# A change to a kernel

A Trainium2 kernel in raw Bass. Each change is traced through the code before it is run; then its result is given, and at the end why.

## The inputs

From the reference program:

~~~python
kernel_name = 'mk_recurrent_d1_jaxref_r8_11203b'
_drawn_inputs = setup_inputs
def setup_inputs(seed: int=0):
    np.random.seed(seed)
    _w = jnp.asarray
    def _L0_attn_setup():
        import jax, jax.numpy as jnp
        import numpy as np
        B, S, E, H = (2, 256, 512, 32)
        D = E // H
        ROPE_BASE = 10000.0
        MASK_VAL = -66504.0
        def _rope(x, cos, sin):
            x1, x2 = jnp.split(x, 2, axis=-1)
            return jnp.concatenate([x1 * cos - x2 * sin, x2 * cos + x1 * sin], axis=-1)
        key = jax.random.key(seed)
        k1, k2, k3, k4, k5 = jax.random.split(key, 5)
        return {'hidden_states': jax.random.normal(k1, (B, S, E), dtype=jnp.float32), 'qkv_w': jax.random.normal(k2, (E, 3 * E), dtype=jnp.float32) * 0.02, 'qkv_b': jax.random.normal(k3, (3 * E,), dtype=jnp.float32) * 0.02, 'out_w': jax.random.normal(k4, (E, E), dtype=jnp.float32) * 0.02, 'out_b': jax.random.normal(k5, (E,), dtype=jnp.float32) * 0.02}
    _L0_attn_in = _L0_attn_setup()
    def _L0_ffn_setup():
        import jax, jax.numpy as jnp
        import numpy as np
        LORA_SCALE = 16.0 / jnp.sqrt(16.0)
        TOP_K = 2
        key = jax.random.key(seed)
        k1, k2, k3, k4 = jax.random.split(key, 4)
        B_, S, D, O, E, R = (4, 256, 512, 512, 4, 16)
        x = jax.random.normal(k1, (B_, S, D), dtype=jnp.float32)
        router_w = jax.random.normal(k2, (E, D), dtype=jnp.float32) * 0.02
        A = jax.random.normal(k3, (E, R, D), dtype=jnp.float32) * 0.02
        B = jax.random.normal(k4, (O,), dtype=jnp.float32)
        B = jax.random.normal(k4, (E, O, R), dtype=jnp.float32) * 0.02
        return {'x': x, 'router_w': router_w, 'A': A, 'B': B}
    _L0_ffn_in = _L0_ffn_setup()
    _d = {'L0_attn_hidden_states': _L0_attn_in['hidden_states'], 'L0_attn_qkv_w': _L0_attn_in['qkv_w'], 'L0_attn_qkv_b': _L0_attn_in['qkv_b'], 'L0_attn_out_w': _L0_attn_in['out_w'], 'L0_attn_out_b': _L0_attn_in['out_b'], 'L0_ffn_router_w': _L0_ffn_in['router_w'], 'L0_ffn_A': _L0_ffn_in['A'], 'L0_ffn_B': _L0_ffn_in['B']}
    _x0 = _d['L0_attn_hidden_states']
    _d['L0_attn_hidden_states'] = jax.random.normal(jax.random.fold_in(jax.random.key(seed), 1), (4, 256, 512), dtype=_x0.dtype)
    del _x0
    return _d
def setup_inputs(seed=0):
    import zlib
    import numpy as np
    out = dict(_drawn_inputs(seed))
    spreads = {}
    factors = {'L0_attn_qkv_w': 8.0,
     'L0_attn_qkv_b': 8.0,
     'L0_attn_out_w': 8.0,
     'L0_attn_out_b': 33.827,
     'L0_ffn_router_w': 8.0,
     'L0_ffn_A': 8.0,
     'L0_ffn_B': 8.0}
    for name, (base, spread) in spreads.items():
        noise = np.random.default_rng([zlib.crc32(name.encode()), seed]).standard_normal(out[name].shape)
        drawn = base * np.exp(spread * noise) if base else spread * noise
        out[name] = jnp.asarray(drawn.astype(out[name].dtype))
    for name, factor in factors.items():
        out[name] = (out[name] * factor).astype(out[name].dtype)
    return out
~~~

## The kernel

This version passes the check below. Parts that the changes do not touch are left out, as marked.

~~~python
from contextlib import ExitStack
import concourse.bass as bass
from concourse import mybir
from concourse.alu_op_type import AluOpType as ALU
F32 = mybir.dt.float32
F32R = mybir.dt.float32r
BF16 = mybir.dt.bfloat16
ACT = mybir.ActivationFunctionType
AX = mybir.AxisListType
P = 128
# ... lines 11 to 75 stand in the diff
    H, D = 32, 16
    HALF = D // 2
    NE, R = 4, 16
    ER = NE * R
    NT = S // P
    KC = E // P
    NU = H // 4
    NG = NU // 2
    SCALE = 1.0 / D ** 0.5
    LORA_SCALE = 16.0 / 16.0 ** 0.5
    EPS = 1e-5
    WC = w_all.shape[1]
    VCUT = 18
    COLS = [(0, E), (E, 2 * E), (2 * E, 2 * E + VCUT * D), (2 * E + VCUT * D, WC)]
    MID = (H - VCUT) * D
    MASK_ID = 163.0
# ... lines 92 to 103 stand in the diff
        def psum(name):
            return ctx.enter_context(nc.psum_tensor(name, [P, 512], F32))
        def sem(name):
            return ctx.enter_context(nc.semaphore(name))
        xs = sb("xs", [P, NB * NT, E])
        xn = sb("xn", [P, NT, E])
        ctx_n = xn
        x_hi = sb("x_hi", [P, NT, KC, P], F32R)
        x_lo = sb("x_lo", [P, NT, KC, P], F32R)
        w_hi = sb("w_hi", [P, KC, WC], F32R)
        w_lo = sb("w_lo", [P, KC, WC], F32R)
        wo_hi = sb("wo_hi", [P, KC, E], F32R)
        wo_lo = sb("wo_lo", [P, KC, E], F32R)
        bias_rows = sb("bias_rows", [2, WC + E], F32R)
        ones_rows = sb("ones_rows", [2, P], F32R)
        minus_row = sb("minus_row", [2, 1])
        expert_out = sb("expert_out", [ER, E])
# ... lines 121 to 126 left out
        stack = sb("stack", [P, 2, H, S], BF16)
        v_ones = sb("v_ones", [P, 2, NT, H, D + 1])
        probs = sb("probs", [P, 6, 512])
        o_t = sb("o_t", [P, NU, S])
        ctx_hi = sb("ctx_hi", [P, KC, P], F32R)
        ctx_lo = sb("ctx_lo", [P, KC, P], F32R)
        fin = sb("fin", [P, 2, E])
        ident = sb("ident", [P, P])
        ident_b = sb("ident_b", [P, P], BF16)
        mask_id = sb("mask_id", [P, P], BF16)
        tri_row = sb("tri_row", [P, P], BF16)
        tri_col = sb("tri_col", [P, P], BF16)
# ... lines 139 to 141 left out
        ln_rs = sb("ln_rs", [P, NT, 1])
        neg_half = sb("neg_half", [P, NT, 1])
        mx = sb("mx", [P, 2, NT, 8])
# ... lines 145 to 151 stand in the diff
        g_eq = sb("g_eq", [P, NT, NE, NE])
        g_rank = sb("g_rank", [P, NT, NE])
        g_max = sb("g_max", [P, NT, 1])
# ... lines 155 to 157 left out
        gm_t = sb("gm_t", [ER, S])
        w_raw = stack[:, :, :, :].rearrange("p a h s -> p (a h s)").bitcast(F32)
        wo_raw = probs[:, :, :].rearrange("p a n -> p (a n)")[:, 0:KC * E].rearrange("p (k n) -> p k n", k=KC)
        bias_raw = qk_rot[0:2, :, :, :].rearrange("p a b n -> p (a b n)")
        bias_hi = o_t[0:2, :, :].rearrange("p a n -> p (a n)")
        w_at, at = [], 0
        for c0, c1 in ((0, E), (E, 2 * E), (2 * E, WC)):
            w_at.append((c0, c1, w_raw[:, at:at + KC * (c1 - c0)].rearrange("p (k n) -> p k n", k=KC)))
# ... lines 166 to 173 stand in the diff
        ident_ready, masks_ready, v_ones_ready = sem("ident_ready"), sem("masks_ready"), sem("v_ones_ready")
        stack_ones = sem("stack_ones")
        w_hi_done, w_lo_done = sem("w_hi_done"), sem("w_lo_done")
        bias_step = sem("bias_step")
        dve_step = sem("dve_step")
# ... lines 179 to 186 stand in the diff
        row_full, row_max = sem("row_full"), sem("row_max")
        mp_ready, m_copied = sem("mp_ready"), sem("m_copied")
        m_in = [sem("m_in0"), sem("m_in1")]
        t_full, exp_done = sem("t_full"), sem("exp_done")
        o_full, o_copied = sem("o_full"), sem("o_copied")
        o_zeroed = sem("o_zeroed")
        ch_ready = sem("ch_ready")
        gate_dl, gate_exp, gm_ready = sem("gate_dl"), sem("gate_exp"), sem("gm_ready")
# ... lines 195 to 211 stand in the diff
            x_v = x.rearrange("b (t p) e -> b p t e", p=P)
            w_v = w_all.rearrange("(k p) n -> p k n", p=P)
            sp.dma_start(xs[:, 0:NT, :], x_v[0]).then_inc(x_in[0], 16)
            for i, (c0, c1, raw) in enumerate(w_at):
                sp.dma_start(raw, w_v[:, :, c0:c1]).then_inc(w_in[i], 16)
# ... lines 217 to 219 left out
            for b in range(1, NB):
                sp.dma_start(xs[:, b * NT:(b + 1) * NT, :], x_v[b]).then_inc(x_in[b], 16)
            for step in ORDER:
                kind = step[0]
                if kind == "stack":
                    _, b, u = step
# ... lines 226 to 228 left out
                    if b:
                        sp.wait_ge(t_full, 3 * (NU * (b - 1) + u + 1))
# ... lines 231 to 238 stand in the diff
            for q in stored:
                sp.wait_ge(q, 16 * (NB * NT // 2))
        @block.gpsimd
        def _(pool):
            n = [0]
            def link(ins):
                n[0] += 1
                ins.then_inc(pool_step, 1)
                pool.wait_ge(pool_step, n[0])
            def masked(tile, value, op, step, mult):
                link(pool.memset(tile[:, :], value))
                return pool.affine_select(out=tile[:, :], in_=tile[:, :], compare_op=op, fill=0.0, base=0,
                                          pattern=[[step, tile.shape[1]]], channel_multiplier=mult)
            link(pool.memset(neg_half[:, :, :], -0.5))
            masked(ident, 1.0, ALU.is_equal, -1, 1).then_inc(ident_ready, 1)
            pool.memset(ones_rows[:, :].bitcast(F32), 1.0).then_inc(bias_step, 1)
            link(pool.memset(minus_row[:, :], -1.0))
            pool.affine_select(out=minus_row[:, :], in_=minus_row[:, :], compare_op=ALU.is_gt, fill=0.0, base=0,
                               pattern=[[1, 1]], channel_multiplier=1).then_inc(bias_step, 1)
            masked(ident_b, 1.0, ALU.is_equal, -1, 1).then_inc(masks_ready, 1)
            masked(mask_id, MASK_ID, ALU.is_equal, -1, 1).then_inc(masks_ready, 1)
            masked(tri_row, MASK_TRI, ALU.is_gt, -1, 1).then_inc(masks_ready, 1)
            masked(tri_col, MASK_TRI, ALU.is_gt, 1, -1).then_inc(masks_ready, 1)
            pool.memset(v_ones[:, :, :, :, D:D + 1].rearrange("p a t h d -> p (a t h) d"), 1.0).then_inc(v_ones_ready, 1)
            for step in ORDER:
                kind = step[0]
                if kind == "ln_stats":
# ... lines 266 to 283 stand in the diff
        @block.scalar
        def _(act):
# ... lines 286 to 289 left out
            def weights_hi(i):
                c0, c1, raw = w_at[i]
                act.wait_ge(w_in[i], 16)
                nc.scalar.activation(w_hi[:, :, c0:c1], raw, ACT.Copy).then_inc(w_hi_done, 1)
            weights_hi(0)
            act.wait_ge(bias_in, 32)
# ... lines 296 to 302 stand in the diff
                    nc.scalar.activation(wo_hi[:, :, :], wo_raw, ACT.Copy).then_inc(w_hi_done, 1)
                if kind == "xt":
# ... lines 305 to 311 stand in the diff
                    _, b, t, w = step
                    wait_misc_full(act, step)
                    if b and nth[step] % 4 == 0:
                        for u in range(NU):
                            act.wait_ge(stack_in[u], 96 * b)
# ... lines 317 to 324 stand in the diff
                    elif b == 0:
                        act.wait_ge(v_ones_ready, 1)
                    h0, h1 = (0, VCUT) if c == 2 else (VCUT, H)
                    cols = (h1 - h0) * D
                    if c == 3:
                        nc.scalar.activation(ar[:, b % 2, t, :], misc(step)[:, cols:cols + ER + NE],
                                             ACT.Copy).then_inc(ar_v_ready, 1)
                    nc.scalar.activation(v_ones[:, b % 2, t, h0:h1, 0:D],
                                         misc(step)[:, 0:cols].rearrange("p (h d) -> p h d", d=D),
                                         ACT.Copy).then_inc(misc_freed(step), 1)
                if kind == "mt":
                    s = step[1]
                    b, g = s // NG, s % NG
# ... lines 338 to 340 left out
                    nc.scalar.activation(m_rows[:, s % 2, :], misc(step)[0:24, 0:P].bitcast(BF16),
                                         ACT.Copy).then_inc(misc_freed(step), 1)
                    wait_misc_read(act, step)
                    if b:
# ... lines 345 to 360 stand in the diff
                    act.wait_ge(o_full, U + 1)
                    if b:
# ... lines 363 to 375 stand in the diff
                    b = step[1]
                    act.wait_ge(gate_dl, b + 1)
                    nc.scalar.activation(g_exp[:, :, :], g_exp[:, :, :], ACT.Exp).then_inc(gate_exp, 1)
                if kind == "delta":
                    _, b, t = step
# ... lines 381 to 384 left out
                    nc.scalar.activation(fin[:, f % 2, :], misc(step)[:, :], ACT.Tanh,
                                         scale=0.5).then_inc(tanh_done, 1)
        @block.vector
        def _(dve):
            n = [0]
            def link(ins):
                n[0] += 1
                ins.then_inc(dve_step, 1)
                dve.wait_ge(dve_step, n[0])
            def weights_lo(i):
                c0, c1, raw = w_at[i]
                dve.wait_ge(w_hi_done, i + 1)
                dve.tensor_tensor(w_lo[:, :, c0:c1], raw, w_hi[:, :, c0:c1].bitcast(F32),
                                  ALU.subtract).then_inc(w_lo_done, 1)
            link(dve.memset(before[:, :, :], 0.0))
            for e in range(1, NE):
# ... lines 401 to 412 stand in the diff
                        last = dve.scalar_tensor_tensor(bias_rows[:, o:o + c1 - c0], bias_hi[:, c0:c1],
                                                        minus_row[:, 0:1], bias_raw[:, c0:c1], ALU.mult, ALU.add)
                    last.then_inc(bias_step, 1)
                    weights_lo(1)
# ... lines 417 to 423 stand in the diff
                if kind == "ln_stats":
                    b = step[1]
# ... lines 426 to 428 left out
                    link(last)
                    for t in range(NT):
                        dve.bn_aggr(ln_mv[:, t, :], ln_st[:, t, :]).then_inc(stats_ready, 1)
                if kind == "ln_apply":
# ... lines 433 to 437 left out
                if kind == "xt":
                    _, b, t = step
# ... lines 440 to 447 stand in the diff
                        dve.wait_ge(rope_done, r - 1)
                    q = misc(step)[:, :].rearrange("p (h d) -> p h d", d=D)
                    dve.tensor_tensor(qk_rot[:, t, w, :].rearrange("p (h d) -> p h d", d=D), q,
                                      cos_t[:, t:t + 1, :].broadcast_to([P, H, D]), ALU.mult)
                    dve.tensor_tensor(
                        rope_sin_part[:, r % 2, :].rearrange("p (h a d) -> p h a d", a=2, d=HALF),
                        misc(step)[:, :].rearrange("p (h a d) -> p h a d", a=2, d=HALF)[:, :, ::-1, :],
                        sin_t[:, t, :].rearrange("p (a d) -> p a d", a=2).unsqueeze(1).broadcast_to([P, H, 2, HALF]),
                        ALU.mult).then_inc(misc_freed(step), 1)
                if kind == "qkt":
                    _, b, t, w = step
                    r = nth[step]
# ... lines 460 to 464 left out
                    dve.tensor_tensor(rest, misc(step)[:, :].rearrange("p (g n) -> p g n", g=4), pw[:, 0, :, :],
                                      ALU.subtract).then_inc(misc_freed(step), 1)
                    wait_misc_read(dve, step)
# ... lines 468 to 486 stand in the diff
                    if s >= 2:
                        wait_misc_full(dve, ("mt", s - 2))
                    m, mp = mx[:, s % 2, :, :], m_parts[:, s % 2, :, :, :]
                    link(dve.tensor_scalar(mp[:, :, 0, :], m, -1.0, None, ALU.mult))
                    link(dve.scalar_tensor_tensor(m_rest[:, :, :], m, -1.0, mp[:, :, 0, :], ALU.mult, ALU.subtract))
                    link(dve.tensor_copy(mp[:, :, 1, :], m_rest[:, :, :]))
                    dve.tensor_tensor(mp[:, :, 2, :], m_rest[:, :, :], mp[:, :, 1, :],
                                      ALU.subtract).then_inc(mp_ready, 1)
                if kind == "otok":
# ... lines 496 to 505 stand in the diff
                    dve.wait_ge(ch_ready, nth[step] + 1)
                    dve.tensor_tensor(ctx_lo[:, :, :], misc(step)[:, :].rearrange("p (k n) -> p k n", k=KC),
                                      ctx_hi[:, :, :].bitcast(F32), ALU.subtract).then_inc(misc_freed(step), 1)
                if kind == "gate_a":
# ... lines 510 to 512 left out
                    for t in range(NT):
                        of_j = lg[:, t:t + 1, :].broadcast_to([P, NE, NE])
                        of_e = lg[:, t, :].unsqueeze(2).broadcast_to([P, NE, NE])
                        dve.tensor_tensor(g_gt[:, t, :, :], of_j, of_e, ALU.is_gt)
                        last = dve.tensor_tensor(g_eq[:, t, :, :], of_j, of_e, ALU.is_equal)
                    link(last)
                    for t in range(NT):
                        last = dve.tensor_tensor(g_eq[:, t, :, :], g_eq[:, t, :, :], before[:, :, :], ALU.mult)
                    link(last)
# ... lines 522 to 526 left out
                if kind == "gate_b":
# ... lines 528 to 531 left out
                    link(dve.tensor_reduce(g_sum[:, :, :], g_exp[:, :, :], AX.X, ALU.add))
                    link(dve.reciprocal(g_sum[:, :, :], g_sum[:, :, :]))
                    link(dve.scalar_tensor_tensor(g_exp[:, :, :], g_exp[:, :, :], LORA_SCALE,
                                                  g_sum[:, :, :].broadcast_to([P, NT, NE]), ALU.mult, ALU.mult))
                    for t in range(NT):
                        last = dve.tensor_tensor(gm[:, t, :].rearrange("p (e r) -> p e r", r=R),
                                                 ar[:, b % 2, t, 0:ER].rearrange("p (e r) -> p e r", r=R),
                                                 g_exp[:, t, :].unsqueeze(2).broadcast_to([P, NE, R]), ALU.mult)
                    last.then_inc(gm_ready, 1)
                if kind == "gmt":
                    wait_misc_full(dve, step)
                    dve.tensor_copy(gm_t[:, :], misc(step)[0:ER, 0:S]).then_inc(misc_freed(step), 1)
                if kind == "delta":
                    _, b, t = step
                    f = NT * b + t
# ... lines 547 to 554 stand in the diff
                    dve.scalar_tensor_tensor(fin[:, f % 2, :], fin[:, f % 2, :], 0.5, misc(step)[:, :], ALU.mult,
# ... lines 556 to 571 stand in the diff
                    if b == 0 and t == 0:
                        pe.wait_ge(ident_ready, 1)
# ... lines 574 to 645 stand in the diff
                    pe.wait_ge(exp_done, 3 * U + 3)
# ... lines 647 to 664 stand in the diff
                if kind == "otok":
                    _, b, half, t = step
                    pe.wait_ge(o_copied, NU * b + 4 * half + 4)
# ... lines 668 to 674 stand in the diff
                        wait_misc_read(pe, ("otok", b, half, t))
# ... lines 676 to 701 stand in the diff
    import concourse.bacc as bacc
    from concourse.bass_utils import run_bass_kernel_spmd
    x = np.ascontiguousarray(L0_attn_hidden_states)
    NB, S, E = x.shape
    H, D = 32, 16
    w_all = np.concatenate([L0_attn_qkv_w, np.transpose(L0_ffn_A.reshape(-1, E)), np.transpose(L0_ffn_router_w)], axis=1)
    bias = np.concatenate([L0_attn_qkv_b, L0_attn_out_b])[None, :]
    w_out = L0_attn_out_w.reshape(4, 8, D, E).transpose(1, 0, 2, 3).reshape(E, E)
    experts_b = np.transpose(L0_ffn_B, (0, 2, 1)).reshape(-1, E)
    half = D // 2
    inv_freq = (1.0 / np.float32(10000.0) ** (np.arange(half, dtype=np.float32) / np.float32(half))).astype(np.float32)
    ang = np.arange(S, dtype=np.float32)[:, None] * inv_freq[None, :]
# ... lines 714 to 725 left out
~~~

## The check

Each version is built for the chip and then run in the instruction-level simulator with its race detector on. The run must end, and the outputs must be finite and agree with the reference within bounds. A version can fail by a data race, a semaphore race, a deadlock, NaN or inf, wrong values, a read of memory that it has not written, or a refusal by the build. The simulator fills memory that was never written with NaN and refuses most reads of bytes that still belong to an earlier tile.

## Change 1, to the kernel above

~~~diff
--- before.py
+++ after.py
@@ -11,65 +11,73 @@
 MASK = -66504.0
 def plan(NB, NU):
     NG = NU // 2
-    order = [("ln_stats", 0), ("ln_apply", 0), ("xt", 0, 0), ("xt", 0, 1)]
-    order += [("proj", 0, t, w) for w in range(2) for t in range(2)]
-    order += [("qkt", 0, t, w) for w in range(2) for t in range(2)]
-    order += [("stack", 0, u) for u in range(NU)]
-    order += [("proj", 0, t, c) for t in range(2) for c in (2, 3)]
+    COST = {"row": 4, "tt": 4, "pv": 9, "mt": 1, "xt": 4, "proj": 7, "qkt": 4, "otok": 4, "ctxt": 4, "gmt": 2,
+            "delta": 9, "wo": 7}
+    def proj(b, t, c):
+        return [("proj", b, t, c, k) for k in range(4)]
+    def wo(b, t):
+        return [("wo", b, t, k) for k in range(4)]
+    def attention(s):
+        rows = [("row", 6 * s + i) for i in range(6)] if s < NB * NG else [None] * 6
+        cols = [("tt", 6 * (s - 1) + i) for i in range(6)] if 1 <= s <= NB * NG else [None] * 6
+        A = 2 * s - 2
+        pvs = [[("pv", U), ("ov", U)] if 0 <= U < NB * NU else [] for U in (A - 1, A)]
+        split, mt = ([("msplit", s)], [("mt", s)]) if s < NB * NG else ([], [])
+        r, c = [[x] if x else [] for x in rows], [[x] if x else [] for x in cols]
+        return (r[0] + c[0] + r[1] + c[1] + r[2] + c[2] + r[3] + pvs[0] + r[4] + c[3] + r[5] + c[4] + split + c[5]
+                + mt + pvs[1])
     def fill(b, g):
         n, last, out = b + 1, b - 1, []
-        if g == 0:
-            if n < NB:
-                out += [("ln_stats", n), ("ln_apply", n), ("xt", n, 0), ("xt", n, 1)]
-                out += [("proj", n, 0, 0), ("proj", n, 1, 0), ("proj", n, 0, 1)]
-            if 0 < b < NB:
-                out += [("stack", b, NU - 2), ("stack", b, NU - 1)]
+        if g == 0 and n < NB:
+            out += [("ln_stats", n), ("ln_apply", n), ("xt", n, 0), ("xt", n, 1)]
+            out += proj(n, 0, 0) + proj(n, 1, 0) + proj(n, 0, 1)
+        if g == 0 and 0 < b < NB:
+            out += [("stack", b, NU - 2), ("stack", b, NU - 1)]
         if g == 1:
             if last >= 0:
-                out += [("otok", last, h, t) for h in range(2) for t in range(2)]
-                out += [("gate_a", last)]
+                out += [("otok", last, 0, 0), ("otok", last, 0, 1)]
             if n < NB:
-                out += [("proj", n, 1, 1)]
-                out += [("qkt", n, t, w) for w in range(2) for t in range(2)]
-                out += [("stack", n, 0), ("stack", n, 1), ("proj", n, 0, 2)]
-            if last >= 0:
-                out += [("gate_b", last), ("gmt", last)]
+                out += proj(n, 1, 1)
+            if n < NB:
+                for w in range(2):
+                    for t in range(2):
+                        out += [("qkt", n, t, w)]
+                out += [("stack", n, 0), ("stack", n, 1)] + proj(n, 0, 2)
         if g == 2:
             if last >= 0:
-                out += [("ctxt", last, 0), ("delta", last, 0), ("wo", last, 0)]
+                out += [("otok", last, 1, 0), ("otok", last, 1, 1), ("delta", last, 0)]
             if n < NB:
-                out += [("proj", n, 0, 3), ("proj", n, 1, 2), ("stack", n, 2), ("stack", n, 3)]
+                out += proj(n, 0, 3)
+            if last >= 0:
+                out += [("ctxt", last, 0)]
+            if n < NB:
+                out += proj(n, 1, 2) + [("stack", n, 2), ("stack", n, 3)]
+            if last >= 0:
+                out += wo(last, 0)
         if g == 3:
             if last >= 0:
-                out += [("ctxt", last, 1), ("delta", last, 1), ("wo", last, 1)]
+                out += [("ctxt", last, 1), ("delta", last, 1)]
             if n < NB:
-                out += [("proj", n, 1, 3), ("stack", n, 4), ("stack", n, 5)]
+                out += proj(n, 1, 3) + [("stack", n, 4), ("stack", n, 5)]
+            if last >= 0:
+                out += wo(last, 1)
+            if b < NB:
+                out += [("gate_a", b), ("gate_b", b), ("gmt", b)]
         return out
+    order = [("ln_stats", 0), ("ln_apply", 0), ("xt", 0, 0), ("xt", 0, 1)]
+    order += proj(0, 0, 0) + proj(0, 1, 0) + proj(0, 0, 1) + [("qkt", 0, 0, 0)] + proj(0, 1, 1)
+    order += [("qkt", 0, 1, 0), ("qkt", 0, 0, 1), ("qkt", 0, 1, 1)]
+    order += [("stack", 0, u) for u in range(NU)]
+    order += proj(0, 0, 2) + proj(0, 1, 2) + proj(0, 0, 3) + proj(0, 1, 3)
     for s in range(NB * NG + NG):
-        b, g = s // NG, s % NG
-        main = []
-        if s < NB * NG:
-            main += [("row", 2 * s)]
-        if 1 <= s <= NB * NG:
-            main += [("tt", 2 * s - 2)]
-        if s < NB * NG:
-            main += [("row", 2 * s + 1)]
-        if 1 <= s <= NB * NG:
-            main += [("pv", 2 * s - 2), ("tt", 2 * s - 1), ("ov", 2 * s - 2), ("pv", 2 * s - 1)]
-        if s < NB * NG:
-            main += [("msplit", s)]
-        if 1 <= s <= NB * NG:
-            main += [("ov", 2 * s - 1)]
-        if s < NB * NG:
-            main += [("mt", s)]
-        more = fill(b, g)
-        done = 0
-        for i, m in enumerate(main):
-            order.append(m)
-            upto = len(more) * (i + 1) // len(main)
-            order += more[done:upto]
-            done = upto
-        order += more[done:]
+        lists = [attention(s), fill(s // NG, s % NG)]
+        whole = [max(1, sum(COST.get(x[0], 0) for x in part)) for part in lists]
+        done = [0, 0]
+        while lists[0] or lists[1]:
+            i = 0 if lists[0] and (not lists[1] or done[0] * whole[1] <= done[1] * whole[0]) else 1
+            step = lists[i].pop(0)
+            done[i] += COST.get(step[0], 0)
+            order.append(step)
     return order
 def bass_attention_times_silu_lora(nc, x, w_all, bias, w_out, experts_b, rope_cos, rope_sin, out):
     NB, S, E = x.shape
@@ -92,12 +100,16 @@
     MASK_TRI = MASK / SCALE / MASK_ID
     assert NT == 2 and WC == 3 * E + ER + NE and MASK_TRI == -1632.0
     ORDER = plan(NB, NU)
-    nth, seen, misc_no = {}, {}, {}
+    nth, seen, misc_no, banked = {}, {}, {}, 0
     for step in ORDER:
         nth[step] = seen.get(step[0], 0)
         seen[step[0]] = nth[step] + 1
-        if step[0] in ("xt", "proj", "qkt", "otok", "ctxt", "gmt", "delta", "wo", "mt"):
-            misc_no[step] = len(misc_no)
+        first = step[0] not in ("proj", "wo") or step[-1] == 0
+        if step[0] in ("xt", "proj", "qkt", "otok", "ctxt", "gmt", "delta", "wo", "mt") and first:
+            misc_no[step] = banked
+            banked += 1
+        elif not first:
+            misc_no[step] = misc_no[step[:-1] + (0,)]
     with ExitStack() as ctx:
         def sb(name, shape, dt=F32):
             return ctx.enter_context(nc.sbuf_tensor(name, shape, dt))
@@ -145,7 +157,8 @@
         m_parts = sb("m_parts", [P, 2, NT, 3, 8], BF16)
         m_rest = sb("m_rest", [P, NT, 8])
         m_rows = sb("m_rows", [24, 2, S], BF16)
-        rsum = sb("rsum", [P, 2, 16])
+        NMISC = 3
+        rsum = sb("rsum", [P, NMISC, 16])
         ar = sb("ar", [P, 2, NT, ER + NE])
         before = sb("before", [P, NE, NE])
         g_gt = sb("g_gt", [P, NT, NE, NE])
@@ -166,8 +179,8 @@
             at += KC * (c1 - c0)
         row_bank = [psum("row_bank0"), psum("row_bank1")]
         t_bank = [psum("t_bank0"), psum("t_bank1")]
-        o_bank = [psum("o_bank0"), psum("o_bank1")]
-        misc_bank = [psum("misc_bank0"), psum("misc_bank1")]
+        o_bank = psum("o_bank")
+        misc_bank = [psum(f"misc_bank{i}") for i in range(NMISC)]
         x_in = [sem(f"x_in{b}") for b in range(NB)]
         w_in = [sem(f"w_in{i}") for i in range(3)]
         wo_in, bias_in, eb_in, rope_in = sem("wo_in"), sem("bias_in"), sem("eb_in"), sem("rope_in")
@@ -179,8 +192,8 @@
         pool_step = sem("pool_step")
         stats_ready, rstd_ready, xn_ready = sem("stats_ready"), sem("rstd_ready"), sem("xn_ready")
         xh_ready, ar_v_ready = sem("xh_ready"), sem("ar_v_ready")
-        misc_full = sem("misc_full")
-        misc_free = [sem("misc_free0"), sem("misc_free1")]
+        misc_full = [sem(f"misc_full{i}") for i in range(NMISC)]
+        misc_free = [sem(f"misc_free{i}") for i in range(NMISC)]
         rope_done = sem("rope_done")
         qh_ready, parts_ready = sem("qh_ready"), sem("parts_ready")
         stack_in = [sem(f"stack_in{u}") for u in range(NU)]
@@ -195,17 +208,17 @@
         tanh_done, out_ready = sem("tanh_done"), sem("out_ready")
         stored = [sem("stored0"), sem("stored1")]
         def misc(step):
-            return misc_bank[misc_no[step] % 2]
+            return misc_bank[misc_no[step] % NMISC]
         def misc_freed(step):
-            return misc_free[misc_no[step] % 2]
+            return misc_free[misc_no[step] % NMISC]
         def wait_misc_full(eng, step):
-            eng.wait_ge(misc_full, misc_no[step] + 1)
+            eng.wait_ge(misc_full[misc_no[step] % NMISC], misc_no[step] // NMISC + 1)
         def wait_misc_free(eng, step):
-            if misc_no[step] >= 2:
-                eng.wait_ge(misc_freed(step), misc_no[step] // 2)
+            if misc_no[step] >= NMISC:
+                eng.wait_ge(misc_freed(step), misc_no[step] // NMISC)
         def wait_misc_read(eng, step):
-            eng.wait_ge(misc_freed(step), misc_no[step] // 2 + 1)
-        rope_no = {step: i for i, step in enumerate(s for s in ORDER if s[0] == "proj" and s[3] < 2)}
+            eng.wait_ge(misc_freed(step), misc_no[step] // NMISC + 1)
+        rope_no = {step: i for i, step in enumerate(s for s in ORDER if s[0] == "proj" and s[3] < 2 and s[4] == KC - 1)}
         block = ctx.enter_context(nc.Block())
         @block.sync
         def _(sp):
@@ -231,8 +244,8 @@
                     for slot, (qp, kp) in enumerate(((0, 0), (0, 1), (0, 2), (1, 0), (1, 1), (2, 0))):
                         sp.dma_start(stack[D * slot:D * (slot + 1), :, 4 * u:4 * u + 4, :],
                                      parts[D * u:D * (u + 1), qp:4 + kp:3 + kp - qp, :, :]).then_inc(stack_in[u], 16)
-                if kind == "wo":
-                    _, b, t = step
+                if kind == "wo" and step[3] == KC - 1:
+                    _, b, t, k = step
                     f = NT * b + t
                     sp.wait_ge(out_ready, f + 1)
                     sp.dma_start(out[b, t * P:(t + 1) * P, :], fin[:, f % 2, :]).then_inc(stored[f % 2], 16)
@@ -266,18 +279,18 @@
                     pool.wait_ge(stats_ready, NT * (nth[step] + 1))
                     link(pool.tensor_scalar(ln_ve[:, :, :], ln_mv[:, :, 1:2], EPS, None, ALU.add))
                     pool.tensor_tensor(ln_rs[:, :, :], ln_ve[:, :, :], neg_half[:, :, :], ALU.pow).then_inc(rstd_ready, 1)
-                if step == ("proj", 0, 0, 0):
+                if step == ("proj", 0, 0, 0, 0):
                     pool.wait_ge(w_lo_done, 3)
                     pool.memset(stack[96:128, 1, :, :], 1.0).then_inc(stack_ones, 1)
                     pool.wait_ge(stack_ones, 1)
-                if kind == "proj" and step[3] < 2:
-                    _, b, t, w = step
+                if kind == "proj" and step[3] < 2 and step[4] == KC - 1:
+                    _, b, t, w, k = step
                     r = rope_no[step]
                     wait_misc_read(pool, step)
                     pool.tensor_tensor(qk_rot[:, t, w, :], qk_rot[:, t, w, :], rope_sin_part[:, r % 2, :],
                                        ALU.add).then_inc(rope_done, 1)
-                if kind == "wo":
-                    _, b, t = step
+                if kind == "wo" and step[3] == KC - 1:
+                    _, b, t, k = step
                     f = NT * b + t
                     wait_misc_read(pool, step)
                     pool.tensor_tensor(fin[:, f % 2, :], fin[:, f % 2, :], xs[:, f, :], ALU.add).then_inc(out_ready, 1)
@@ -296,7 +309,7 @@
             nc.scalar.activation(bias_hi.bitcast(F32R), bias_raw, ACT.Copy).then_inc(bias_step, 1)
             for step in ORDER:
                 kind = step[0]
-                if step == ("proj", 0, 0, 0):
+                if step == ("proj", 0, 0, 0, 0):
                     weights_hi(1)
                     weights_hi(2)
                     act.wait_ge(wo_in, 16)
@@ -305,7 +318,7 @@
                     _, b, t = step
                     wait_misc_full(act, step)
                     if b:
-                        wait_misc_full(act, ("proj", b - 1, t, 3))
+                        wait_misc_full(act, ("proj", b - 1, t, 3, 0))
                     nc.scalar.activation(x_hi[:, t, :, :], misc(step)[:, :].rearrange("p (k n) -> p k n", k=KC),
                                          ACT.Copy).then_inc(xh_ready, 1)
                 if kind == "qkt":
@@ -317,8 +330,8 @@
                     nc.scalar.activation(parts[:, 3 * w, :, t * P:(t + 1) * P],
                                          misc(step)[:, :].rearrange("p (g n) -> p g n", g=4),
                                          ACT.Copy).then_inc(qh_ready, 1)
-                if kind == "proj" and step[3] >= 2:
-                    _, b, t, c = step
+                if kind == "proj" and step[3] >= 2 and step[4] == KC - 1:
+                    _, b, t, c, k = step
                     wait_misc_full(act, step)
                     if b >= 2:
                         act.wait_ge(o_full, NU * (b - 1))
@@ -345,16 +358,15 @@
                         act.wait_ge(t_full, 3 * (NU * (b - 1) + 2 * g + 2))
                     act.dma_start(stack[96:99, 0, 8 * g:8 * g + 8, :], m_rows[:, s % 2, :]).then_inc(m_in[s % 2], 16)
                 if kind == "tt":
-                    U = step[1]
-                    for i in range(3):
-                        n = 3 * U + i
-                        act.wait_ge(t_full, n + 1)
-                        if U >= 2 and i == 0:
-                            act.wait_ge(o_full, U - 1)
-                        if U == 0 and i == 0:
-                            act.wait_ge(w_lo_done, 4)
-                        nc.scalar.activation(probs[:, n % 6, :], t_bank[n % 2][:, :], ACT.Exp,
-                                             scale=SCALE).then_inc(exp_done, 1)
+                    n = step[1]
+                    U = n // 3
+                    act.wait_ge(t_full, n + 1)
+                    if U >= 2 and n % 3 == 0:
+                        act.wait_ge(o_full, U - 1)
+                    if n == 0:
+                        act.wait_ge(w_lo_done, 4)
+                    nc.scalar.activation(probs[:, n % 6, :], t_bank[n % 2][:, :], ACT.Exp,
+                                         scale=SCALE).then_inc(exp_done, 1)
                 if kind == "ov":
                     U = step[1]
                     b, u = U // NU, U % NU
@@ -363,13 +375,13 @@
                         wait_misc_full(act, ("otok", b - 1, u // 4, 1))
                     elif u == 0:
                         act.wait_ge(bias_step, 4)
-                    nc.scalar.activation(o_t[:, u, :], o_bank[U % 2][:, 0:S], ACT.Copy).then_inc(o_copied, 1)
+                    nc.scalar.activation(o_t[:, u, :], o_bank[:, 0:S], ACT.Copy).then_inc(o_copied, 1)
                 if kind == "ctxt":
                     _, b, t = step
                     wait_misc_full(act, step)
                     f = NT * b + t
                     if f:
-                        wait_misc_full(act, ("wo", (f - 1) // NT, (f - 1) % NT))
+                        wait_misc_full(act, ("wo", (f - 1) // NT, (f - 1) % NT, 0))
                     nc.scalar.activation(ctx_hi[:, :, :], misc(step)[:, :].rearrange("p (k n) -> p k n", k=KC),
                                          ACT.Copy).then_inc(ch_ready, 1)
                 if kind == "gate_a":
@@ -401,12 +413,10 @@
                 last = dve.memset(before[:, e, 0:e], 1.0)
             link(last)
             link(dve.memset(bias_rows[:, :].bitcast(F32), 0.0))
-            for bank in o_bank:
-                last = dve.memset(bank[:, 0:S], 0.0)
-            last.then_inc(o_zeroed, 1)
+            dve.memset(o_bank[:, 0:S], 0.0).then_inc(o_zeroed, 1)
             for step in ORDER:
                 kind = step[0]
-                if step == ("proj", 0, 0, 0):
+                if step == ("proj", 0, 0, 0, 0):
                     weights_lo(0)
                     dve.wait_ge(bias_step, 3)
                     for o, c0, c1 in ((0, 0, 3 * E), (WC, 3 * E, 4 * E)):
@@ -417,7 +427,7 @@
                     weights_lo(2)
                     dve.wait_ge(rope_in, 32)
                     dve.wait_ge(bias_step, 4)
-                if step == ("proj", 0, 0, 2):
+                if step == ("proj", 0, 0, 2, 0):
                     dve.wait_ge(w_hi_done, 4)
                     dve.tensor_tensor(wo_lo[:, :, :], wo_raw, wo_hi[:, :, :].bitcast(F32),
                                       ALU.subtract).then_inc(w_lo_done, 1)
@@ -440,8 +450,8 @@
                     dve.wait_ge(xh_ready, nth[step] + 1)
                     dve.tensor_tensor(x_lo[:, t, :, :], misc(step)[:, :].rearrange("p (k n) -> p k n", k=KC),
                                       x_hi[:, t, :, :].bitcast(F32), ALU.subtract).then_inc(misc_freed(step), 1)
-                if kind == "proj" and step[3] < 2:
-                    _, b, t, w = step
+                if kind == "proj" and step[3] < 2 and step[4] == KC - 1:
+                    _, b, t, w, k = step
                     r = rope_no[step]
                     wait_misc_full(dve, step)
                     if r >= 2:
@@ -468,19 +478,13 @@
                     link(dve.tensor_copy(pw[:, 1, :, :], rest))
                     dve.tensor_tensor(pw[:, 2, :, :], rest, pw[:, 1, :, :], ALU.subtract).then_inc(parts_ready, 1)
                 if kind == "row":
-                    U = step[1]
-                    s, o = U // 2, 4 * (U % 2)
-                    m = mx[:, s % 2, :, :]
-                    for i in range(3):
-                        n_ = 3 * U + i
-                        dve.wait_ge(row_full, n_ + 1)
-                        bank = row_bank[n_ % 2][:, :]
-                        if i == 0:
-                            dve.tensor_reduce(m[:, 0, o:o + 4], bank.rearrange("p (h n) -> p h n", h=4), AX.X,
-                                              ALU.max).then_inc(row_max, 1)
-                        else:
-                            dve.tensor_reduce(m[:, 1, o + 2 * i - 2:o + 2 * i], bank.rearrange("p (h n) -> p h n", h=2),
-                                              AX.X, ALU.max).then_inc(row_max, 1)
+                    n_ = step[1]
+                    U, i = n_ // 3, n_ % 3
+                    m, o = mx[:, U // 2 % 2, :, :], 4 * (U % 2)
+                    t, h0, h1 = (0, o, o + 4) if i == 0 else (1, o + 2 * i - 2, o + 2 * i)
+                    dve.wait_ge(row_full, n_ + 1)
+                    dve.tensor_reduce(m[:, t, h0:h1], row_bank[n_ % 2][:, :].rearrange("p (h n) -> p h n", h=h1 - h0),
+                                      AX.X, ALU.max).then_inc(row_max, 1)
                 if kind == "msplit":
                     s = step[1]
                     dve.wait_ge(row_max, 6 * (s + 1))
@@ -496,10 +500,10 @@
                     _, b, half, t = step
                     wait_misc_full(dve, step)
                     o = misc(step)[:, :].rearrange("p (h d) -> p h d", d=2 * D)
-                    link(dve.reciprocal(rsum[:, misc_no[step] % 2, :].rearrange("p (h d) -> p h d", d=1), o[:, :, D:D + 1]))
+                    link(dve.reciprocal(rsum[:, misc_no[step] % NMISC, :].rearrange("p (h d) -> p h d", d=1), o[:, :, D:D + 1]))
                     dve.tensor_tensor(
                         ctx_n[:, t, half * 256:(half + 1) * 256].rearrange("p (h d) -> p h d", d=D), o[:, :, 0:D],
-                        rsum[:, misc_no[step] % 2, :].rearrange("p (h d) -> p h d", d=1).broadcast_to([P, 16, D]),
+                        rsum[:, misc_no[step] % NMISC, :].rearrange("p (h d) -> p h d", d=1).broadcast_to([P, 16, D]),
                         ALU.mult).then_inc(misc_freed(step), 1)
                 if kind == "ctxt":
                     _, b, t = step
@@ -547,8 +551,8 @@
                     dve.wait_ge(tanh_done, f + 1)
                     dve.scalar_tensor_tensor(fin[:, f % 2, :], fin[:, f % 2, :], 1.0, misc(step)[:, :], ALU.add,
                                              ALU.mult).then_inc(misc_freed(step), 1)
-                if kind == "wo":
-                    _, b, t = step
+                if kind == "wo" and step[3] == KC - 1:
+                    _, b, t, k = step
                     f = NT * b + t
                     wait_misc_full(dve, step)
                     wait_misc_read(dve, ("delta", b, t))
@@ -556,16 +560,18 @@
                                              ALU.mult).then_inc(misc_freed(step), 1)
         @block.tensor
         def _(pe):
-            def three_passes(bank, cols, hi, lo, rhs_hi, rhs_lo, bias_at):
-                for k in range(KC):
-                    for a, w in ((hi, rhs_hi), (hi, rhs_lo), (lo, rhs_hi)):
-                        pe.matmul(bank[:, 0:cols], a[:, k, :], w[:, k, :], start=(k == 0 and a is hi and w is rhs_hi),
-                                  stop=False)
-                return pe.matmul(bank[:, 0:cols], ones_rows[:, :], bias_rows[:, bias_at:bias_at + cols],
-                                 start=False, stop=True)
+            def three_passes(step, k, cols, hi, lo, rhs_hi, rhs_lo, bias_at):
+                bank = misc(step)[:, 0:cols]
+                pe.matmul(bank, hi, rhs_hi, start=(k == 0), stop=False)
+                pe.matmul(bank, hi, rhs_lo, start=False, stop=False)
+                last = pe.matmul(bank, lo, rhs_hi, start=False, stop=False)
+                if k == KC - 1:
+                    last = pe.matmul(bank, ones_rows[:, :], bias_rows[:, bias_at:bias_at + cols], start=False,
+                                     stop=True)
+                    last.then_inc(misc_full[misc_no[step] % NMISC], 1)
             for step in ORDER:
                 kind = step[0]
-                if step in misc_no:
+                if step in misc_no and (kind not in ("proj", "wo") or step[-1] == 0):
                     wait_misc_free(pe, step)
                 if kind == "xt":
                     _, b, t = step
@@ -574,72 +580,70 @@
                     pe.wait_ge(xn_ready, nth[step] + 1)
                     for k in range(KC):
                         last = pe.transpose(misc(step)[:, k * P:(k + 1) * P], xn[:, t, k * P:(k + 1) * P], ident[:, :])
-                    last.then_inc(misc_full, 1)
+                    last.then_inc(misc_full[misc_no[step] % NMISC], 1)
                 if kind == "proj":
-                    _, b, t, c = step
-                    wait_misc_read(pe, ("xt", b, t))
-                    if b == 0:
+                    _, b, t, c, k = step
+                    if k == 0:
+                        wait_misc_read(pe, ("xt", b, t))
+                    if b == 0 and k == 0:
                         pe.wait_ge(w_lo_done, min(c, 2) + 1)
                         pe.wait_ge(bias_step, 4)
                     c0, c1 = COLS[c]
-                    three_passes(misc(step), c1 - c0, x_hi[:, t, :, :], x_lo[:, t, :, :], w_hi[:, :, c0:c1],
-                                 w_lo[:, :, c0:c1], c0).then_inc(misc_full, 1)
+                    three_passes(step, k, c1 - c0, x_hi[:, t, k, :], x_lo[:, t, k, :], w_hi[:, k, c0:c1],
+                                 w_lo[:, k, c0:c1], c0)
                 if kind == "qkt":
                     _, b, t, w = step
-                    pe.wait_ge(rope_done, rope_no[("proj", b, t, w)] + 1)
+                    pe.wait_ge(rope_done, rope_no[("proj", b, t, w, KC - 1)] + 1)
                     for g in range(4):
                         last = pe.transpose(misc(step)[:, g * P:(g + 1) * P], qk_rot[:, t, w, g * P:(g + 1) * P],
                                             ident[:, :])
-                    last.then_inc(misc_full, 1)
+                    last.then_inc(misc_full[misc_no[step] % NMISC], 1)
                 if kind == "row":
-                    U = step[1]
+                    n = step[1]
+                    U, i = n // 3, n % 3
                     b, u = U // NU, U % NU
                     pe.wait_ge(stack_in[u], 96 * (b + 1))
-                    if U == 0:
+                    if n == 0:
                         pe.wait_ge(masks_ready, 4)
-                    for i in range(3):
-                        n = 3 * U + i
-                        if n >= 2:
-                            pe.wait_ge(row_max, n - 1)
-                        heads = range(4) if i == 0 else range(2 * i - 2, 2 * i)
-                        t = 0 if i == 0 else 1
-                        bank = row_bank[n % 2][:, :].rearrange("p (h n) -> p h n", h=len(heads))
-                        width = 512 // len(heads)
-                        pe.matmul(bank[:, :, t * P:(t + 1) * P], tri_row[:, :],
-                                  mask_id[:, :].unsqueeze(1).broadcast_to([P, len(heads), P]), start=True, stop=False,
-                                  skip_group_check=True)
-                        for j, h in enumerate(heads):
-                            last = pe.matmul(bank[:, j, :], stack[0:96, 0, 4 * u + h, t * P:(t + 1) * P],
-                                             stack[0:96, 1, 4 * u + h, 0:width], start=False, stop=True,
-                                             skip_group_check=True)
-                        last.then_inc(row_full, 1)
+                    if n >= 2:
+                        pe.wait_ge(row_max, n - 1)
+                    heads = range(4) if i == 0 else range(2 * i - 2, 2 * i)
+                    t = 0 if i == 0 else 1
+                    bank = row_bank[n % 2][:, :].rearrange("p (h n) -> p h n", h=len(heads))
+                    width = 512 // len(heads)
+                    pe.matmul(bank[:, :, t * P:(t + 1) * P], tri_row[:, :],
+                              mask_id[:, :].unsqueeze(1).broadcast_to([P, len(heads), P]), start=True, stop=False,
+                              skip_group_check=True)
+                    for j, h in enumerate(heads):
+                        last = pe.matmul(bank[:, j, :], stack[0:96, 0, 4 * u + h, t * P:(t + 1) * P],
+                                         stack[0:96, 1, 4 * u + h, 0:width], start=False, stop=True,
+                                         skip_group_check=True)
+                    last.then_inc(row_full, 1)
                 if kind == "mt":
                     s = step[1]
                     pe.wait_ge(mp_ready, s + 1)
                     for t in range(NT):
                         last = pe.transpose(misc(step)[0:24, t * 64:(t + 1) * 64].bitcast(BF16),
                                             m_parts[:, s % 2, t, :, :].rearrange("p a h -> p (a h)"), ident_b[:, :])
-                    last.then_inc(misc_full, 1)
+                    last.then_inc(misc_full[misc_no[step] % NMISC], 1)
                 if kind == "tt":
-                    U = step[1]
-                    b, u = U // NU, U % NU
-                    s = U // 2
+                    n = step[1]
+                    U, i = n // 3, n % 3
+                    b, u, s = U // NU, U % NU, U // 2
                     pe.wait_ge(m_in[s % 2], 16 * (s // 2 + 1))
-                    for i in range(3):
-                        n = 3 * U + i
-                        if n >= 2:
-                            pe.wait_ge(exp_done, n - 1)
-                        heads = range(4) if i == 2 else range(2 * i, 2 * i + 2)
-                        kb, q0 = (1, P) if i == 2 else (0, 0)
-                        bank = t_bank[n % 2][:, :].rearrange("p (h n) -> p h n", h=len(heads))
-                        pe.matmul(bank[:, :, 0:P], tri_col[:, :],
-                                  mask_id[:, :].unsqueeze(1).broadcast_to([P, len(heads), P]), start=True, stop=False,
-                                  skip_group_check=True)
-                        for j, h in enumerate(heads):
-                            last = pe.matmul(bank[:, j, :], stack[0:99, 1, 4 * u + h, kb * P:(kb + 1) * P],
-                                             stack[0:99, 0, 4 * u + h, q0:S], start=False, stop=True,
-                                             skip_group_check=True)
-                        last.then_inc(t_full, 1)
+                    if n >= 2:
+                        pe.wait_ge(exp_done, n - 1)
+                    heads = range(4) if i == 2 else range(2 * i, 2 * i + 2)
+                    kb, q0 = (1, P) if i == 2 else (0, 0)
+                    bank = t_bank[n % 2][:, :].rearrange("p (h n) -> p h n", h=len(heads))
+                    pe.matmul(bank[:, :, 0:P], tri_col[:, :],
+                              mask_id[:, :].unsqueeze(1).broadcast_to([P, len(heads), P]), start=True, stop=False,
+                              skip_group_check=True)
+                    for j, h in enumerate(heads):
+                        last = pe.matmul(bank[:, j, :], stack[0:99, 1, 4 * u + h, kb * P:(kb + 1) * P],
+                                         stack[0:99, 0, 4 * u + h, q0:S], start=False, stop=True,
+                                         skip_group_check=True)
+                    last.then_inc(t_full, 1)
                 if kind == "pv":
                     U = step[1]
                     b, u = U // NU, U % NU
@@ -647,18 +651,17 @@
                     if u == 0:
                         for t in range(NT):
                             for c in (2, 3):
-                                wait_misc_read(pe, ("proj", b, t, c))
+                                wait_misc_read(pe, ("proj", b, t, c, KC - 1))
                     if U == 0:
                         pe.wait_ge(o_zeroed, 1)
-                    if U >= 2:
-                        pe.wait_ge(o_copied, U - 1)
-                    ob = o_bank[U % 2]
+                    else:
+                        pe.wait_ge(o_copied, U)
                     for kb in range(2):
                         for h in range(4):
                             n = 3 * U + (2 if kb else h // 2)
                             width = S - kb * P
                             at = h * width if kb else (h % 2) * width
-                            last = pe.matmul(ob[32 * h:32 * h + D + 1, kb * P:S], v_ones[:, b % 2, kb, 8 * h + u, :],
+                            last = pe.matmul(o_bank[32 * h:32 * h + D + 1, kb * P:S], v_ones[:, b % 2, kb, 8 * h + u, :],
                                              probs[:, n % 6, at:at + width], start=(kb == 0), stop=(kb == 1),
                                              skip_group_check=True)
                     last.then_inc(o_full, 1)
@@ -668,7 +671,7 @@
                     for j in range(4):
                         last = pe.transpose(misc(step)[:, j * P:(j + 1) * P],
                                             o_t[:, 4 * half + j, t * P:(t + 1) * P], ident[:, :])
-                    last.then_inc(misc_full, 1)
+                    last.then_inc(misc_full[misc_no[step] % NMISC], 1)
                 if kind == "ctxt":
                     _, b, t = step
                     for half in range(2):
@@ -676,26 +679,26 @@
                     for k in range(KC):
                         last = pe.transpose(misc(step)[:, k * P:(k + 1) * P], ctx_n[:, t, k * P:(k + 1) * P],
                                             ident[:, :])
-                    last.then_inc(misc_full, 1)
+                    last.then_inc(misc_full[misc_no[step] % NMISC], 1)
                 if kind == "gmt":
                     b = step[1]
                     pe.wait_ge(gm_ready, b + 1)
                     for t in range(NT):
                         last = pe.transpose(misc(step)[0:ER, t * P:(t + 1) * P], gm[:, t, :], ident[:, :])
-                    last.then_inc(misc_full, 1)
+                    last.then_inc(misc_full[misc_no[step] % NMISC], 1)
                 if kind == "delta":
                     _, b, t = step
                     wait_misc_read(pe, ("gmt", b))
                     if b == 0:
                         pe.wait_ge(eb_in, 16)
                     pe.matmul(misc(step)[:, :], gm_t[:, t * P:(t + 1) * P], expert_out[:, :], start=True,
-                              stop=True).then_inc(misc_full, 1)
+                              stop=True).then_inc(misc_full[misc_no[step] % NMISC], 1)
                 if kind == "wo":
-                    _, b, t = step
+                    _, b, t, k = step
                     wait_misc_read(pe, ("ctxt", b, t))
                     if b == 0:
                         pe.wait_ge(w_lo_done, 4)
-                    three_passes(misc(step), E, ctx_hi, ctx_lo, wo_hi, wo_lo, WC).then_inc(misc_full, 1)
+                    three_passes(step, k, E, ctx_hi[:, k, :], ctx_lo[:, k, :], wo_hi[:, k, :], wo_lo[:, k, :], WC)
 def kernel(L0_attn_hidden_states, L0_attn_qkv_w, L0_attn_qkv_b, L0_attn_out_w, L0_attn_out_b, L0_ffn_router_w,
            L0_ffn_A, L0_ffn_B):
     import numpy as np
~~~

### Trace

1. Hunks in order.
- `plan`: row/tt split per bank use; proj/wo split into four k pieces; otok, gate and gmt moved; cost-weighted merge of two lists.
- Numbering: `misc_no` given only at k=0, other pieces inherit it.
- `rsum` becomes [P,3,16]; `o_bank` goes from two to one; `misc_bank` from two to three.
- `misc_full` becomes three semaphores, as does `misc_free`; helpers use NMISC; `rope_no` keys on k=3.
- SP, Pool, ACT, DVE: proj/wo work only at k=3; tt one exp per step; row one reduce per step; `o_bank[:, 0:S]`.
- PE: `three_passes` does one k; row/tt take n; pv waits `o_copied >= U`.

2. Space. PSUM holds row 2, t 2, o 1 and misc 3, which is 8 tensors of [P,512] F32 at 2 KiB each. That is exactly the eight banks. SBUF grows by 64 bytes in `rsum`.

3. Plan, with NU=8 and NG=4. At s=0, A=-2: six rows, msplit(0), mt(0), no tt or pv. At s=1, A=0: tt 0..5 and pv(0) at the end. At s=2: tt 6..11, pv(1) after the fourth row, pv(2) at the end. At s=16 (NB=4): tt 90..95, pv(29), pv(30). At s=17: pv(31). Every U appears once, ascending. Empty lists are handled by the `lists[0] and` test and the `not lists[1]` test.

4. Does the single `o_bank` deadlock or race? pv(U) waits `o_copied, U`, met by ov(U-1), which stands before pv(U) in ORDER. ACT's ov(U-1) waits `o_full, U`. At s=2: exps 6, 7, 8, then ov(1), then exps 9.. on ACT. Exp 6 (U=2) waits o_full>=1, from pv(0) at s=1. Exp 9 (U=3) waits o_full>=2, from pv(1), placed before tt 9. PE tt 8 waits exp_done>=7, which is exp 6. At s=16, exp 93 (U=31) waits o_full>=30, pv(29), likewise earlier. No cycle. The first matmul of each h has start=True in its own 32-partition quadrant; kb=1 then adds at columns P:S. The PSUM page clears bits per bank and quadrant, so four heads do not disturb one another. ACT's read lies between o_full and o_copied, so no collision arises.

5. `probs` slots: exp n writes n%6; the last reader of that slot is pv(U-2), covered by `o_full, U - 1` at n%3==0. For slots 0..3 aliasing `wo_raw`, n==0 waits w_lo_done 4, incremented at ("proj",0,0,2,0), which exists in ORDER.

6. Three misc banks. Start: xt0=0, xt1=1, proj(0,0,0)=2, proj(0,1,0)=3, proj(0,0,1)=4, qkt(0,0,0)=5. Number 3 uses bank 0 and waits misc_free0>=1; qkt 5 waits misc_free2>=1, freed by DVE for number 2. `wait_misc_full` for 5 asks misc_full2>=2; increments on bank 2 come from numbers 2 and 5 only. A proj increments only at k=3, so one increment per number. Can a later number lap an open proj? Only mt can enter between k pieces, since the fill list is sequential; mt takes m+1, a different bank. No lap. PE waits for a free bank only at k=0, and later pieces write the same bank in queue order.

7. Does splitting the shared `misc_full` lose an order? Old transitive uses rest on PE completing matmuls in program order, which the TensorE page states. `wait_misc_full(act, ("proj", b-1, t, 3, 0))` resolves to the number whose increment follows k=3, so x_hi is fully read. The wo key works the same way before ctx_hi is rewritten. `rsum` slot misc_no%3 is reused only after that number was freed by its own tensor_tensor.

8. Row and tt pieces. n=0: U=0, i=0, o=0, writes m[:,0,0:4]. n=4: U=1, i=1, o=4, writes m[:,1,4:6]. n=5 writes m[:,1,6:8]. n=6: U=2, `U // 2 % 2`=1. These match the old addresses. PE row n waits row_max n-1. msplit waits row_max 6(s+1), all rows earlier in DVE order. tt waits m_in for s=U//2, loaded by mt in the previous s.

9. Stacks. stack(n,0),(n,1) sit at (b,g1) and wait t_full 3(8b+2), reached by tt of that same g1. stack(b,6),(b,7) at g0 wait U=8b-1, whose tt is in g0; row u=6 is at g3. qkt(n) at g1 makes ACT wait stack_in>=96(b+1), all issued by then; the tt pieces they need are in g0, ahead of it for ACT as well. No cycle.

10. `v_ones`: for proj(2,0,2,3) ACT waits o_full>=8, so pv(7), in the middle of s=5. Attention's share before pv(7) is 28 of 67; proj(2,0,2,3) is the last fill item, later in ORDER. PE could not be held before pv(7) by it.

11. Moved output side. otok(last,0) at g1 needs o_copied 8·last+4, already met. otok(last,1) at g2 needs 8·last+8; ov(8·last+7) is in the middle of g1. ov(8b) waits for otok(b-1,0,1), first in fill g1. ov(8b+4) falls in g3, after otok(b-1,1,1) in g2. ctxt(last,0) follows both halves and waits for their reads.

12. Gates. gate_a(b), gate_b(b), gmt(b) are now at (b,g3). Does `gm_t` get overwritten while delta reads it? delta(b-1,1) is earlier in that same fill list; DVE's copy waits for gmt's misc_full, after that matmul on PE. `ar[b%2]` is next written by proj(b+2,0,3) at (b+1,g2); delta(b,0) precedes it there, and PE waits for gmt(b) read, after gm_ready. So ACT's write, behind misc_full of that proj, is ordered. gm is rewritten only after DVE passed gmt(b-1). For b=3, the gates are at s=15 and delta(3,0) at s=18.

13. Rope order. `rope_no` gives (0,0)=0, (1,0)=1, (0,1)=2, (1,1)=3. qkt(0,0,0) waits rope_done>=1. New is that it stands between r=2 and r=3. DVE's r=3 waits rope_done>=2, which Pool gives from r=0 and r=1. The qkt lines that define `rest` and its waits are left out; a wait there for all four rope results would hang, but nothing printed shows one. `qk_rot[t,w]` is overwritten after the next batch's proj misc_full, later on PE than qkt.

14. `fin` and stores: Pool and SP act at k=3 of wo only, counts f+1, two stores per slot per pair as before. The last wait of 16·4 per slot is unchanged. The accumulation group left open across k pieces shares its bank with no other step.

15. Weighing: no printed line yields a fault. The riskiest new access is pv(U) into the single `o_bank` while ov(U-1) may still read, closed by `pe.wait_ge(o_copied, U)`. Residual doubt lies in the unseen qkt and ln_apply lines under the new order. The forecast is a pass.

Verdict before the run: it passes the check (chance of passing: 84 in 100).

### Result

The version passed the check.

## Why change 1 passed

A near version deadlocked:

~~~text
DeadlockException: Deadlock detected!
simulate(): machine quiescent with 29 timeline(s) still parked — deadlock:
  core 0 I-1332: parked on SemWait { wait: SyncWait { sync_type: semaphore, id: 125, ant_name: Some("misc_full0"), wait_mode: sem_ge_imm, wait_value: Some(15), wait_reg: None }, receive_overhead_ns: 7 }
  core 0 I-183: parked on SemWait { wait: SyncWait { sync_type: semaphore, id: 133, ant_name: Some("parts_ready"), wait_mode: sem_ge_imm, wait_value: Some(12), wait_reg: None }, receive_overhead_ns: 0 }
[cut]
~~~

From that version to this one:

~~~diff
--- before.py
+++ after.py
@@ -35,8 +35,8 @@
             out += [("stack", b, NU - 2), ("stack", b, NU - 1)]
         if g == 1:
+            if last >= 0:
+                out += [("otok", last, 0, 0), ("otok", last, 0, 1)]
             if n < NB:
                 out += proj(n, 1, 1)
-            if last >= 0:
-                out += [("otok", last, h, t) for h in range(2) for t in range(2)]
             if n < NB:
                 for w in range(2):
@@ -46,11 +46,13 @@
         if g == 2:
             if last >= 0:
-                out += [("ctxt", last, 0), ("delta", last, 0)]
+                out += [("otok", last, 1, 0), ("otok", last, 1, 1), ("delta", last, 0)]
             if n < NB:
                 out += proj(n, 0, 3)
             if last >= 0:
-                out += wo(last, 0)
+                out += [("ctxt", last, 0)]
             if n < NB:
                 out += proj(n, 1, 2) + [("stack", n, 2), ("stack", n, 3)]
+            if last >= 0:
+                out += wo(last, 0)
         if g == 3:
             if last >= 0:
~~~

The order is fragile where `otok` stands relative to `pv`. On PE, `otok` waits for `o_copied` at `NU * b + 4 * half + 4`, so `otok(0,1,0)` needs 8, hence `ov(7)` and so `pv(7)`. PE issues in order, so `pv(7)` must precede it in ORDER. In attention(5), A=8 and `pvs[0]` is `pv(7)`, which stands behind cost 28 of 67. The passing version puts `otok(last,1,t)` in g2, one s later.

The near version put all four in g1 after `proj(n, 1, 1)`. Its fill costs 28+16+16+28=88. With 28 attention and 36 fill done, `28*88`=2464 exceeds `36*67`=2412. The merge therefore takes `otok(0,1,0)` before `pv(7)`: PE waits for a copy whose matmuls stand behind it.

The message fits. Counting banks, `proj(2,1,1)` is number 39 and `otok(0,1,0)` is 42, so its readers wait for `misc_full0` at 42//3+1=15. That I-1332 is such a reader is likely, since the message names no step. `parts_ready` 12 is likely a batch-2 stack, whose `qkt` steps stand behind the same PE wait. The deciding rule comes from the code: whatever a wait needs, through other engines, from the waiting engine itself must stand earlier in that engine's program.

On a chip. No chip run of this version is shown, and a pass in the simulator leaves that open.

The trace in hindsight. The forecast was right. Step 11 decided it: "ov(8·last+7) is in the middle of g1", with `otok(last,1)` in g2. Recounting with A=2s-2 confirms this.

Two slips change nothing. Step 11 calls `otok(b-1,0,1)` "first in fill g1"; it is second, after `otok(b-1,0,0)`. Step 14 says "two stores per slot per pair"; a pair f=2b, 2b+1 gives one store per slot, four in all over four batches, which is what its 16·4 needs.

Step 15 ranks the single `o_bank` as riskiest, though the near run broke at the `otok` placement. Step 13 left a doubt about unseen `qkt` lines, and step 15 added `ln_apply`; the pass settles both for the simulator.

To carry over. When steps are moved in a merged static order shared by in-order engines, run the merge arithmetic and check that each PE wait, such as `otok` on `o_copied`, has its feeding `pv` earlier in that order.
